# A change to a kernel

A Trainium2 kernel in raw Bass for eight cores. Each change is traced through the code before it is run; then its result is given, and at the end why.

## The inputs

From the reference program:

~~~python
kernel_name = 'mk_sandwich_d1_jaxref_1024_b598ff'
def setup_inputs(seed: int = 0):
    np.random.seed(seed)
    _w = jnp.asarray
    def _L0_attn_setup():
        import jax, jax.numpy as jnp
        import numpy as np
        B, N, E, H = (8, 2048, 1024, 16)
        D = E // H
        key = jax.random.key(seed)
        kx, kw1, kb1, kw2, kb2 = jax.random.split(key, 5)
        scale = 0.02
        return {'x': jax.random.normal(kx, (B, N, E), dtype=jnp.float32), 'Wqkv': jax.random.normal(kw1, (3 * E, E), dtype=jnp.float32) * scale, 'bqkv': jax.random.normal(kb1, (3 * E,), dtype=jnp.float32) * scale, 'Wo': jax.random.normal(kw2, (E, E), dtype=jnp.float32) * scale, 'bo': jax.random.normal(kb2, (E,), dtype=jnp.float32) * scale}
    _L0_attn_in = _L0_attn_setup()
    def _L0_ffn_setup():
        import jax, jax.numpy as jnp
        import numpy as np
        EPS = 1e-05
        def rmsnorm(x):
            return x * jax.lax.rsqrt(jnp.mean(x * x, axis=-1, keepdims=True) + EPS)
        def act_quant(x):
            scale = 127.0 / jnp.clip(jnp.max(jnp.abs(x), axis=-1, keepdims=True), 1e-05)
            q = jnp.clip(jnp.round(x * scale), -128.0, 127.0) / scale
            return x + jax.lax.stop_gradient(q - x)
        def weight_quant(w):
            scale = 1.0 / jnp.clip(jnp.mean(jnp.abs(w)), 1e-05)
            q = jnp.clip(jnp.round(w * scale), -1.0, 1.0) / scale
            return w + jax.lax.stop_gradient(q - w)
        def bitlinear(x, w, b):
            xq = act_quant(rmsnorm(x))
            wq = weight_quant(w)
            return jnp.einsum('bsd,fd->bsf', xq, wq) + b
        key = jax.random.key(seed)
        k0, k1, k2 = jax.random.split(key, 3)
        B, S, D, F = (2, 8192, 1024, 4096)
        x = jax.random.normal(k0, (B, S, D), dtype=jnp.float32)
        w1 = jax.random.normal(k1, (F, D), dtype=jnp.float32) * (1.0 / np.sqrt(D))
        b1 = jnp.zeros((F,), dtype=jnp.float32)
        w2 = jax.random.normal(k2, (D, F), dtype=jnp.float32) * (1.0 / np.sqrt(F))
        b2 = jnp.zeros((D,), dtype=jnp.float32)
        return {'x': x, 'w1': w1, 'b1': b1, 'w2': w2, 'b2': b2}
    _L0_ffn_in = _L0_ffn_setup()
    _d = {
        "L0_attn_x": _L0_attn_in["x"],
        "L0_attn_Wqkv": _L0_attn_in["Wqkv"],
        "L0_attn_bqkv": _L0_attn_in["bqkv"],
        "L0_attn_Wo": _L0_attn_in["Wo"],
        "L0_attn_bo": _L0_attn_in["bo"],
        "L0_ffn_w1": _L0_ffn_in["w1"],
        "L0_ffn_b1": _L0_ffn_in["b1"],
        "L0_ffn_w2": _L0_ffn_in["w2"],
        "L0_ffn_b2": _L0_ffn_in["b2"],
    }
    _x0 = _d["L0_attn_x"]
    _d["L0_attn_x"] = jax.random.normal(jax.random.fold_in(jax.random.key(seed), 1), (8, 8192, 1024), dtype=_x0.dtype)
    del _x0
    return _d
~~~

## The kernel

This version passes the check below. Parts that the changes do not touch are left out, as marked.

~~~python
import numpy as np
import ml_dtypes
from contextlib import ExitStack
import concourse.bass as bass
import concourse.mybir as mybir
from concourse.bass_utils import run_bass_kernel_spmd
F32 = mybir.dt.float32
F16 = mybir.dt.float16
BF16 = mybir.dt.bfloat16
FP8 = mybir.dt.float8e4
AX = mybir.AxisListType.X
ALU = mybir.AluOpType
ACT = mybir.ActivationFunctionType
E, H, D, FF = 1024, 16, 64, 4096
EPS = 1e-5
MAGIC = 1536.0
NST = 16
MEAN_SLOT = 25
LAG_V, LAG_S, LAG_O = 2, 4, 5
class Own:
    def __init__(self, eng, sem):
        self.eng, self.sem, self.n = eng, sem, 0
    def done(self, ins):
        self.n += 1
        ins.then_inc(self.sem, 1)
    def wait(self):
        self.eng.wait_ge(self.sem, self.n)
def build_program(nst=NST, mean_slot=MEAN_SLOT):
    s_len = 512 * nst
    nt = 4 * nst
# ... lines 31 to 33 left out
    def ext(name, shape, dt=F32):
        return nc.dram_tensor(name, shape, dt, kind="ExternalInput").ap()
# ... lines 36 to 42 left out
    db1 = ext("b1", [1, FF])
    dw2 = ext("w2T", [FF, E])
    db2 = ext("b2", [1, E])
    dqm = ext("qmask", [8, 128], BF16)
    dkm = ext("kmask", [8, 128], BF16)
    did = ext("ident", [128, 128], BF16)
    dout = nc.dram_tensor("out", [s_len, E], F32, kind="ExternalOutput").ap()
    vscr = nc.dram_tensor("vscr", [nt, 2, 64, E], BF16, kind="Internal").ap()
    oscr = nc.dram_tensor("oscr", [nst, 128, 8, 16, 32], BF16, kind="Internal").ap()
    w1scr = nc.dram_tensor("w1scr", [128, 4 * FF], BF16, kind="Internal").ap()
    w2scr = nc.dram_tensor("w2scr", [128, 16 * E], BF16, kind="Internal").ap()
    with ExitStack() as ctx:
        def tile(stack, name, shape, dt=F32):
            return stack.enter_context(nc.sbuf_tensor(name, shape, dt))
        nhalf = tile(ctx, "nhalf", [128, 4])
        idb = tile(ctx, "idb", [128, 128], BF16)
        mmag = tile(ctx, "mmag", [128, 1])
        pmag = tile(ctx, "pmag", [128, 1])
        m192 = tile(ctx, "m192", [128, 1])
        p192 = tile(ctx, "p192", [128, 1])
        wtot = tile(ctx, "wtot", [128, 2])
        wmean = tile(ctx, "wmean", [128, 2])
        wsc = tile(ctx, "wsc", [128, 2])
        wm127 = tile(ctx, "wm127", [128, 2])
        bny = tile(ctx, "bny", [128, 12])
        bnz = tile(ctx, "bnz", [128, 12])
        bnf = tile(ctx, "bnf", [128, 12])
        gm = tile(ctx, "gm", [128, 4])
        mvy = [tile(ctx, "mvy%d" % i, [128, 2]) for i in range(2)]
        mvz = [tile(ctx, "mvz%d" % i, [128, 2]) for i in range(2)]
        mvf = [tile(ctx, "mvf%d" % i, [128, 2]) for i in range(2)]
        cy = [tile(ctx, "cy%d" % i, [128, 1]) for i in range(6)]
        k2 = [tile(ctx, "k2_%d" % i, [128, 1]) for i in range(6)]
        two = tile(ctx, "two", [128, 18])
        ry, rz, ra, rf, rg, ssg, k1, ssh, gca = ([two[:, 2 * n + i:2 * n + i + 1] for i in range(2)] for n in range(9))
        pts = tile(ctx, "pts", [128, 8])
        pt = [pts[:, i:i + 1] for i in range(8)]
        sv = tile(ctx, "sv", [128, 10])
        cf, amx, mcl, rcl, cca, ccb, gmx, gcl, grc = (sv[:, i:i + 1] for i in range(9))
        with ExitStack() as actx:
            xs = [tile(actx, "xs%d" % i, [128, E]) for i in range(4)]
            wst = [tile(actx, "wst%d" % i, [128, 1024]) for i in range(3)]
            wr = tile(actx, "wr", [128, 1024], BF16)
            w8 = [tile(actx, "w8_%d" % i, [128, 1024], FP8) for i in range(2)]
            wq = tile(actx, "wq", [128, 8, 3 * E], BF16)
            tT = [tile(actx, "tT%d" % i, [128, 8, 512], BF16) for i in range(2)]
            tn = [tile(actx, "tn%d" % i, [128, E], BF16) for i in range(2)]
            qT, kT = [None, None], [None, None]
            for i in range(2):
                qT[i] = tile(actx, "qT%d" % i, [72, 64 * 128], BF16)
                kT[i] = tile(actx, "kT%d" % i, [72, 64 * 128], BF16)
            oT = [tile(actx, "oT%d" % i, [128, 8, 16, 32], BF16) for i in range(2)]
            vh = [tile(actx, "vh%d" % i, [128, 16, D], BF16) for i in range(4)]
            vn = [tile(actx, "vn%d" % i, [128, E], BF16) for i in range(2)]
            pT = tile(actx, "pT", [128, 16, 128], BF16)
            bvb = tile(actx, "bvb", [128, E])
            sc = tile(actx, "sc", [128, 16, 32])
            pn = tile(actx, "pn", [128, 16, 32], BF16)
            bqk = tile(actx, "bqk_sb", [128, 16])
            wacc = tile(actx, "wacc", [128, 64])
            bnx = tile(actx, "bnx", [128, 4, 12])
            mvx = tile(actx, "mvx", [128, 4, 2])
            vex = tile(actx, "vex", [128, 4])
# ... lines 106 to 110 left out
        with ExitStack() as bctx:
            wo = tile(bctx, "wo", [128, 8, E], BF16)
            ol = [tile(bctx, "ol%d" % i, [128, 8, 128], BF16) for i in range(3)]
            xb, zb = [None] * 2, [None] * 5
            xb[0] = tile(bctx, "xb0", [128, E])
            bob = tile(bctx, "bob", [128, E])
            uq = tile(bctx, "uq", [128, E], F16)
            w1 = tile(bctx, "w1", [128, 8, FF], FP8)
            yb = tile(bctx, "yb", [128, E])
            zb[0] = tile(bctx, "zb0", [128, E])
            zb[1] = tile(bctx, "zb1", [128, E])
            uT = [tile(bctx, "uT%d" % i, [128, 128, 8], BF16) for i in range(2)]
            ust = tile(bctx, "ust", [128, E], BF16)
            for i in range(2, 5):
                zb[i] = tile(bctx, "zb%d" % i, [128, E])
            xb[1] = tile(bctx, "xb1", [128, E])
            b2b = tile(bctx, "b2b", [128, E])
            b1b = tile(bctx, "b1b", [128, FF])
            hb = tile(bctx, "hb", [128, FF])
            w2 = tile(bctx, "w2", [128, 32, E], FP8)
            gT = [tile(bctx, "gT%d" % i, [128, 128, 32], BF16) for i in range(2)]
            gq = tile(bctx, "gq", [128, FF], F16)
            gsq = tile(bctx, "gsq", [128, FF], BF16)
            fb = [tile(bctx, "fb%d" % i, [128, E]) for i in range(2)]
        with ExitStack() as pa:
            pj = pa.enter_context(nc.psum_tensor("pj", [128, 3, 512], F32))
            pX = pa.enter_context(nc.psum_tensor("pX", [128, 8, 128], BF16))
            pS = pa.enter_context(nc.psum_tensor("pS", [128, 2, 512], F32))
            pO = pa.enter_context(nc.psum_tensor("pO", [128, 2, 512], F32))
        with ExitStack() as pb:
            pY = pb.enter_context(nc.psum_tensor("pY", [128, E], F32))
            pH = pb.enter_context(nc.psum_tensor("pH", [128, 2, 1024], F32))
            pF = pb.enter_context(nc.psum_tensor("pF", [128, E], F32))
        names = ["wqL%d" % i for i in range(6)]
        names += ["xF%d" % i for i in range(4)] + ["xL%d" % i for i in range(4)] + ["wL%d" % i for i in range(3)]
        names += ["idL", "vW0", "vW1", "w8S0", "w8S1", "cL", "woL", "mskL", "ptZ"]
        names += ["vR%d" % i for i in range(4)]
        names += ["mvR", "rsR", "tNm", "tX", "tE", "uqT", "uC", "uLs", "uLp", "pjR", "qkE", "vE", "sR", "dS", "eP", "nD", "tD", "avR",
                  "oE", "oF", "aA", "totR", "meanR", "mS", "wrR", "w8R", "onesR"]
        names += ["gcR", "gqT", "gQ"] + ["gL%d" % i for i in range(4)] + ["w1L", "w2L", "boL", "b1L", "b2L"] + ["oL%d" % i for i in range(3)]
        names += ["xbL0", "xbL1", "oSt0", "oSt1", "oStZ", "fRh"]
        names += ["yR", "hR", "fR", "yE", "hE", "fE", "gE", "zE", "dY", "dZ", "dF", "aZ", "sQ", "uR", "gR",
                  "oR", "pRy", "pRz", "pRg", "pRf", "vO", "gO", "sO"]
        SM = {}
        for name in names:
            SM[name] = ctx.enter_context(nc.semaphore(name))
        def w_src(q):
            if q < 32:
                r0 = 256 * (q // 8) + q // 4 % 2
                return dw1[r0:r0 + 255:2, 1024 * (q % 4):1024 * (q % 4) + 1024]
            r0 = 256 * ((q - 32) // 2) + q % 2
            return dw2[r0:r0 + 255:2, :]
        def w_dst(q):
            if q < 32:
                return w1scr[:, 512 * q:512 * q + 512]
            return w2scr[:, 512 * (q - 32):512 * (q - 32) + 512]
        def rows_out(j):
            r0 = 32 * (j // 4)
            return dout.rearrange("(h r) e -> h r e", h=16)[4 * (j % 4):4 * (j % 4) + 4, r0:r0 + 32, :]
        def x_pair(T):
            return dx[128 * T:128 * T + 128, :].rearrange("(r c p) e -> p c r e", r=8, c=8)
        def sync_prog(sp):
            def write_v(T):
                sp.wait_ge(SM["vE"], 2 * T + 2)
                for l in range(2):
                    sp.dma_start(out=vscr[T, l], in_=vn[T % 2][l:128:2, :]
                                 ).then_inc(SM["vW%d" % (T % 2)], 16)
            def read_v(T):
                sp.wait_ge(SM["vW%d" % (T % 2)], 32 * (T // 2 + 1))
                if T >= 4:
                    sp.wait_ge(SM["avR"], T - 3)
                for l in range(2):
                    sp.dma_start(out=vh[T % 4][l:128:2], in_=vscr[T, l].rearrange("(g t) (h d) -> (t h) g d", t=4, d=D)
                                 ).then_inc(SM["vR%d" % (T % 4)], 16)
            def flush_o(hb):
                sp.wait_ge(SM["oE"], 4 * hb + 4)
                sp.dma_start(out=oscr[hb], in_=oT[hb % 2][:]).then_inc(SM["oF"], 16)
# ... lines 188 to 193 left out
            def rows(t, j):
                r0 = 32 * (j // 4)
                return t.rearrange("(h r) e -> h r e", h=16)[4 * (j % 4):4 * (j % 4) + 4, r0:r0 + 32, :]
            def load_o(j):
                if j >= 3:
                    sp.wait_ge(SM["yR"], j - 2)
                sp.dma_start(out=ol[j % 3][:], in_=oscr[j // 4, :, :, 4 * (j % 4):4 * (j % 4) + 4, :].rearrange("p c h r -> p c (h r)")
                             ).then_inc(SM["oL%d" % (j % 3)], 16)
            def load_xb(j):
                if j >= 2:
                    sp.wait_ge(SM["zE"], j - 1)
                sp.dma_start(out=xb[j % 2][:], in_=rows(dx, j)).then_inc(SM["xbL%d" % (j % 2)], 16)
# ... lines 206 to 209 left out
            for s in range(nt + LAG_O):
                if 1 <= s <= nt:
                    write_v(s - 1)
                if 0 <= s - LAG_V < nt:
                    read_v(s - LAG_V)
                if s >= LAG_O + 4 and (s - LAG_O) % 4 == 0:
                    flush_o((s - LAG_O) // 4 - 1)
                if s == nt - 1:
# ... lines 218 to 245 left out
            def move_u(y):
                sp.wait_ge(SM["uqT"], y + 1)
                if y >= 2:
                    sp.wait_ge(SM["hR"], 4 * (y - 1))
                for b in range(4):
                    for j in range(2):
                        sp.dma_start(out=uT[y % 2][32 * b:32 * b + 32, 32 * j:32 * j + 32, :],
                                     in_=ust[32 * j:32 * j + 32, 256 * b:256 * b + 256]).then_inc(SM["uLs"], 16)
            for it in range(nt + 3):
                if it + 2 < nt:
                    load_xb(it + 2)
                if it + 3 < nt:
                    load_o(it + 3)
                q = it - 1
                if 0 <= q < nt:
                    if q == 0:
                        sp.wait_ge(SM["oF"], 16 * nst)
                    if q >= 2:
                        sp.wait_ge(SM["fR"], q - 1)
                    for b in range(4):
                        sp.wait_ge(SM["gqT"], 4 * q + b + 1)
                        for j in range(4 if q < nt - 1 else 2):
                            sp.dma_start(out=gT[q % 2][32 * b:32 * b + 32, 32 * j:32 * j + 32, :],
                                         in_=gsq[32 * j:32 * j + 32, 1024 * b:1024 * b + 1024]
                                         ).then_inc(SM["gL%d" % j], 16)
                if it + 1 < nt:
                    move_u(it + 1)
                a = it - 3
                if 0 <= a < nt - 1:
                    sp.wait_ge(SM["oR"], a + 1)
                    sp.dma_start(out=rows(dout, a), in_=fb[a % 2][:]).then_inc(SM["oSt%d" % (a % 2)], 16)
            for half in range(2):
                sp.wait_ge(SM["oR"], nt + half)
                for h in range(2):
                    sp.dma_start(out=rows(dout, nt - 1)[h, :, 512 * half:512 * half + 512],
                                 in_=fb[(nt - 1) % 2][32 * h:32 * h + 32, 512 * half:512 * half + 512]
                                 ).then_inc(SM["oStZ"], 16)
            sp.wait_ge(SM["oSt0"], 8 * nt)
            sp.wait_ge(SM["oSt1"], 8 * nt - 16)
            sp.wait_ge(SM["oStZ"], 128)
        def pool_prog(g):
            own = Own(g, SM["gO"])
            own.done(g.memset(nhalf[:], -0.5))
            def rstd(T):
                i = T % 4
                g.wait_ge(SM["mvR"], T + 1)
                own.done(g.tensor_scalar(vex[:, i:i + 1], mvx[:, i, 1:2], EPS, None, ALU.add))
                own.wait()
                g.tensor_tensor(rsx[:, i:i + 1], vex[:, i:i + 1], nhalf[:, 0:1], ALU.pow).then_inc(SM["rsR"], 1)
            def load_x(T):
                g.wait_ge(SM["tNm"], T - 3)
                for p in range(2):
                    g.dma_start(out=xs[T % 4][64 * p:64 * p + 64, :], in_=x_pair(T)[p]).then_inc(SM["xL%d" % (T % 4)], 16)
            def load_wq(c):
                g.dma_start(out=wq[:, :, 512 * c:512 * c + 512],
                            in_=dwq[:, 512 * c:512 * c + 512].rearrange("(a p) f -> p a f", p=128)
                            ).then_inc(SM["wqL%d" % c], 16)
            for c in (0, 4, 5, 1, 2, 3):
                load_wq(c)
            for T in range(4):
                rstd(T)
            for mt, src in ((qT[0], dqm), (kT[0], dkm), (qT[1], dqm), (kT[1], dkm)):
                g.dma_start(out=mt[64:72, :].rearrange("p (g q) -> p g q", g=64),
                            in_=src[:, None, :].broadcast_to([8, 64, 128])).then_inc(SM["mskL"], 16)
            for T in range(4, nt):
                rstd(T)
                if T >= 5 and T + 3 < nt:
                    load_x(T + 3)
            g.wait_ge(SM["tNm"], nt)
            g.dma_start(out=wo[:], in_=dwo.rearrange("(a p) f -> p a f", p=128)).then_inc(SM["woL"], 16)
            nh = nhalf[:, 0:1]
            for it in range(-1, nt + 3):
                a, b, y = it - 3, it, it + 1
                if 0 <= a < nt:
                    g.wait_ge(SM["dF"], a + 1)
                    own.done(g.tensor_scalar(pt[0][:], mvf[a % 2][:, 1:2], EPS, None, ALU.add))
                    own.wait()
                    g.tensor_tensor(rf[a % 2][:], pt[0][:], nh, ALU.pow).then_inc(SM["pRf"], 1)
                if y < nt:
                    g.wait_ge(SM["dY"], y + 1)
                    own.done(g.tensor_scalar(pt[1][:], mvy[y % 2][:, 1:2], EPS, None, ALU.add))
                    own.wait()
                    g.tensor_tensor(ry[y % 2][:], pt[1][:], nh, ALU.pow).then_inc(SM["pRy"], 1)
                    g.wait_ge(SM["dZ"], y + 1)
                    own.done(g.tensor_scalar(pt[2][:], mvz[y % 2][:, 1:2], EPS, None, ALU.add))
                    own.wait()
                    own.done(g.tensor_tensor(rz[y % 2][:], pt[2][:], nh, ALU.pow))
                    own.wait()
                    own.done(g.tensor_tensor(pt[3][:], mvz[y % 2][:, 1:2], rz[y % 2][:], ALU.mult))
                    own.wait()
                    own.done(g.tensor_tensor(pt[4][:], pt[3][:], rz[y % 2][:], ALU.mult))
                    own.wait()
                    own.done(g.tensor_scalar(pt[5][:], pt[4][:], EPS, None, ALU.add))
                    own.wait()
                    own.done(g.tensor_tensor(pt[6][:], pt[5][:], nh, ALU.pow))
                    own.wait()
                    g.tensor_tensor(ra[y % 2][:], pt[6][:], rz[y % 2][:], ALU.mult).then_inc(SM["pRz"], 1)
                    g.wait_ge(SM["uqT"], y + 1)
                    if y >= 2:
# ... lines 345 to 349 left out
                if 0 <= b < nt:
                    g.wait_ge(SM["sQ"], 2 * b + 2)
                    own.done(g.tensor_scalar(pt[7][:], ssg[b % 2][:], ssh[b % 2][:], EPS, ALU.add, ALU.add))
                    own.wait()
                    g.tensor_tensor(rg[b % 2][:], pt[7][:], nh, ALU.pow).then_inc(SM["pRg"], 1)
        def tensor_prog(t):
            def turn(T):
                t.wait_ge(SM["tNm"], T + 1)
                if T >= 1:
                    t.wait_ge(SM["tE"], T)
                for et in range(8):
                    ins = t.transpose(pX[:, et, :], tn[T % 2][:, 128 * et:128 * et + 128], idb[:])
                ins.then_inc(SM["tX"], 1)
            def bank_free(n):
                if n >= 3:
                    s, u = divmod(n - 3, 6)
                    if u < 4:
                        t.wait_ge(SM["qkE"], 4 * s + u + 1)
                    else:
                        t.wait_ge(SM["vE"], 2 * s + u - 3)
            def proj_qk(s, u):
# ... lines 371 to 373 left out
                if k == 0:
                    t.wait_ge(SM["tE"], 4 * st + 4)
                if st == 0 and u == 0:
                    t.wait_ge(SM["wqL%d" % i], 16)
                bank_free(n)
# ... lines 379 to 382 left out
            def proj_v(s, half):
                st, i = divmod(s, 4)
                n = 6 * s + 4 + half
                if s == 0:
                    t.wait_ge(SM["wqL%d" % (4 + half)], 16)
                bank_free(n)
                for et in range(8):
                    ins = t.matmul(pj[:, n % 3, :], tT[st % 2][:, et, 128 * i:128 * i + 128],
                                   wq[:, et, 2 * E + 512 * half:2 * E + 512 * half + 512],
                                   start=(et == 0), stop=(et == 7))
                ins.then_inc(SM["pjR"], 1)
# ... lines 394 to 408 left out
            def attend(T):
                t.wait_ge(SM["tD"], T + 1)
                t.wait_ge(SM["vR%d" % (T % 4)], 32 * (T // 4 + 1))
                t.wait_ge(SM["oE"], T)
                for c in range(8):
                    for p in range(2):
                        g = 8 * p + c
                        ins = t.matmul(pO[64 * p:64 * p + 64, c // 4, 128 * (c % 4):128 * (c % 4) + 128],
                                       vh[T % 4][:, g, :], pT[:, g, :], start=True, stop=True)
                ins.then_inc(SM["avR"], 1)
            def proj_y(y):
                t.wait_ge(SM["oL%d" % (y % 3)], 16 * (y // 3 + 1))
                if y >= 1:
                    t.wait_ge(SM["yE"], y)
                for half in range(2):
                    for et in range(8):
                        ins = t.matmul(pY[:, 512 * half:512 * half + 512], ol[y % 3][:, et, :],
                                       wo[:, et, 512 * half:512 * half + 512],
                                       start=(et == 0), stop=(et == 7))
                ins.then_inc(SM["yR"], 1)
# ... lines 429 to 460 left out
            t.wait_ge(SM["dS"], nt)
            for it in range(nt + 3):
                b, c = it, it - 2
                for ch in range(4):
                    if 0 <= b < nt:
# ... lines 466 to 478 left out
                    if 0 <= c < nt:
# ... lines 480 to 486 left out
                        if c == nt - 1:
# ... lines 488 to 492 left out
                            if ch == 1:
                                ins.then_inc(SM["fRh"], 1)
                            if ch == 3:
                                ins.then_inc(SM["fR"], 1)
# ... lines 497 to 502 left out
                        if ch == 3:
                            ins.then_inc(SM["fR"], 1)
                if it + 2 < nt:
                    proj_y(it + 2)
        def scalar_prog(s):
            own = Own(s, SM["sO"])
            def evac_qk(sl, u):
# ... lines 510 to 513 left out
                if n == 0:
                    s.wait_ge(SM["cL"], 32)
                if k == 0 and st >= 2:
                    s.wait_ge(SM["sR"], 4 * (st - 1))
                dst = (qT if k < 8 else kT)[st % 2]
                view = dst[0:64, :].rearrange("p (n h l) -> p n h l", h=16, l=2)
                h0 = 2 * (k % 8)
                src = pj[:, n % 3, :].rearrange("p (n l) -> p n l", l=2)
                s.activation(view[:, :, h0, :], src[0:64], ACT.Identity, bias=bqk[0:64, k:k + 1])
                s.activation(view[:, :, h0 + 1, :], src[64:128], ACT.Identity,
                             bias=bqk[64:128, k:k + 1]).then_inc(SM["qkE"], 1)
            def expo(T):
                s.wait_ge(SM["dS"], T + 1)
                s.activation(sc[:], sc[:], ACT.Exp, scale=0.03125).then_inc(SM["eP"], 1)
            def load_w(q):
                s.dma_start(out=wst[q % 3][:], in_=w_src(q % 64)).then_inc(SM["wL%d" % (q % 3)], 16)
            def prep(q):
# ... lines 531 to 540 left out
                else:
# ... lines 542 to 544 left out
                        s.wait_ge(SM["aA"], 64)
                    else:
                        s.wait_ge(SM["w8R"], k)
                        s.dma_start(out=w_dst(k - 1), in_=w8[(k - 1) % 2][:].bitcast(BF16)).then_inc(SM["w8S%d" % ((k - 1) % 2)], 16)
                    s.activation(wr[:], wst[q % 3][:], ACT.Identity, bias=p192[:, 0:1],
                                 scale=wsc[:, col:col + 1]).then_inc(SM["wrR"], 1)
                    s.wait_ge(SM["wrR"], k + 1)
                    if k >= 2:
                        s.wait_ge(SM["w8S%d" % (k % 2)], 16 * (k // 2))
                    s.activation(w8[k % 2][:], wr[:], ACT.Sign, bias=m192[:, 0:1],
                                 saturate=False).then_inc(SM["w8R"], 1)
                    if k == 63:
                        s.wait_ge(SM["w8R"], 64)
                        s.dma_start(out=w_dst(63), in_=w8[1][:].bitcast(BF16)).then_inc(SM["w8S1"], 16)
                if q + 2 < 128:
                    load_w(q + 2)
            def evac_t(T):
                s.wait_ge(SM["tX"], T + 1)
                if T >= 8 and T % 4 == 0:
                    s.wait_ge(SM["pjR"], 24 * (T // 4 - 1))
                s.activation(tT[(T // 4) % 2][:, :, 128 * (T % 4):128 * (T % 4) + 128], pX[:],
                             ACT.Copy).then_inc(SM["tE"], 1)
            def center_u(y):
                s.wait_ge(SM["uLs"], 128 * (y + 1))
                s.wait_ge(SM["uLp"], 128 * (y + 1))
                s.activation(uT[y % 2][:], uT[y % 2][:].bitcast(F16), ACT.Identity,
                             bias=mmag[:, 0:1]).then_inc(SM["uC"], 1)
            def center_g(q, j):
                s.wait_ge(SM["gL%d" % j], 64 * (q + 1))
                part = gT[q % 2][:, 32 * j:32 * j + 32, :]
                s.activation(part, part.bitcast(F16), ACT.Identity, bias=mmag[:, 0:1]).then_inc(SM["gQ"], 1)
            def square(b, lo, hi, acc):
                s.wait_ge(SM["gE"], 4 * b + hi // 1024)
                if b >= 1:
                    s.wait_ge(SM["gqT"], 4 * b)
                s.activation(gq[:, lo:hi].bitcast(BF16), hb[:, lo:hi], ACT.Square, scale=1.0 / 64.0,
                             accum_out=acc[:]).then_inc(SM["sQ"], 1)
            def quant_g(b, j):
                if j == 0:
                    s.wait_ge(SM["sQ"], 2 * b + 2)
                    s.wait_ge(SM["gcR"], b + 1)
                src = hb[:].rearrange("p (k b f) -> p k b f", b=4, f=64)[:, :, j, :]
                dst = gq[:].rearrange("p (k b f) -> p k b f", b=4, f=64)[:, :, j, :]
                s.activation(dst, src, ACT.Identity, bias=pmag[:, 0:1],
                             scale=gca[b % 2][:, 0:1]).then_inc(SM["gR"], 1)
            def abs_z(y):
                s.wait_ge(SM["dZ"], y + 1)
                s.activation(yb[:], zb[y % 5][:], ACT.Abs, bias=mvz[y % 2][:, 0:1],
                             scale=-1.0).then_inc(SM["aZ"], 1)
            def evac_o(T):
                hb2, i = divmod(T, 4)
                s.wait_ge(SM["avR"], T + 1)
                if i == 0:
                    s.wait_ge(SM["oF"], 16 * (hb2 - 1))
                for bank in range(2):
                    dst = oT[hb2 % 2][:, 4 * bank:4 * bank + 4, :, 8 * i:8 * i + 8]
                    for l in range(2):
                        ins = s.activation(dst[:, :, :, l::2].rearrange("p c h t -> p c t h"),
                                           pO[:, bank, :].rearrange("p (c t h l) -> p c t h l", c=4, t=4, l=2)[:, :, :, :, l],
                                           ACT.Copy)
                ins.then_inc(SM["oE"], 1)
            def preps(sl):
                if sl < mean_slot:
                    return min(64, 3 * max(sl - 3, 0))
                return 64 + min(64, 64 * (sl - mean_slot) // (nt - 1 - mean_slot))
            for T in range(4):
                evac_t(T)
            for sl in range(nt + LAG_O):
                todo = list(range(preps(sl), preps(sl + 1)))
                if 0 <= sl - LAG_S < nt:
                    expo(sl - LAG_S)
                if nt <= sl < nt + LAG_O:
                    evac_o(sl - LAG_O)
                if sl == nt + 1:
                    abs_z(0)
                if sl == nt + LAG_O - 1:
                    center_u(0)
                for u in range(4):
                    if sl < nt:
                        evac_qk(sl, u)
                    if u == 1 and sl + 4 < nt:
                        evac_t(sl + 4)
                    if u == 0 and len(todo) > 2:
                        prep(todo.pop(0))
                for q in todo:
                    prep(q)
            s.wait_ge(SM["avR"], nt)
            s.wait_ge(SM["vW0"], 16 * nt)
            s.wait_ge(SM["vW1"], 16 * nt)
            for it in range(nt + 3):
                b, y, q = it, it + 1, it - 1
                for c in range(4):
                    if 0 <= b < nt:
                        s.wait_ge(SM["hE"], 4 * b + c + 1)
                        s.activation(hb[:, 1024 * c:1024 * c + 1024], hb[:, 1024 * c:1024 * c + 1024],
                                     ACT.Gelu).then_inc(SM["gE"], 1)
                    if c == 0 and y < nt:
                        abs_z(y)
                    if c == 2 and 0 <= b < nt:
                        square(b, 0, 2048, ssg[b % 2])
                    if 0 <= q < nt and c == 2:
                        center_g(q, 0)
                        center_g(q, 1)
                    if 0 <= q < nt and c == 3:
                        center_g(q, 2)
                if 0 <= b < nt:
                    square(b, 2048, FF, ssh[b % 2])
                if y < nt:
                    center_u(y)
                if 0 <= q < nt:
                    center_g(q, 3)
                if 0 <= b < nt:
                    for j in range(4):
                        quant_g(b, j)
                if b == nt - 1:
                    for j in range(4):
                        s.wait_ge(SM["gqT"], 4 * b + j + 1)
                        for i in range(2, 4):
                            s.dma_start(out=gT[b % 2][32 * j:32 * j + 32, 32 * i:32 * i + 32, :],
                                        in_=gsq[32 * i:32 * i + 32, 1024 * j:1024 * j + 1024]
                                        ).then_inc(SM["gL%d" % i], 16)
            for half in range(2):
                s.wait_ge(SM["oR"], nt + half)
                for h in range(2, 4):
                    s.dma_start(out=rows_out(nt - 1)[h, :, 512 * half:512 * half + 512],
                                in_=fb[(nt - 1) % 2][32 * h:32 * h + 32, 512 * half:512 * half + 512]
                                ).then_inc(SM["oStZ"], 16)
        def vector_prog(v):
            own = Own(v, SM["vO"])
            own.done(v.memset(ones[:], 1.0))
            own.done(v.memset(m192[:], -192.0))
            own.done(v.memset(p192[:], 192.0))
            own.done(v.memset(mmag[:], -MAGIC))
            own.done(v.memset(pmag[:], MAGIC))
            own.done(v.memset(pT[:], 0.0))
            def ln_stats(T):
                i = T % 4
                if T < 8:
                    v.wait_ge(SM["xF%d" % i], 32 * (T // 4 + 1))
                else:
                    v.wait_ge(SM["xL%d" % i], 32 * (T // 4 - 1))
                own.done(v.bn_stats(bnx[:, i, 0:6], xs[i][:, 0:512]))
                own.done(v.bn_stats(bnx[:, i, 6:12], xs[i][:, 512:1024]))
                own.wait()
                v.bn_aggr(mvx[:, i, :], bnx[:, i, :]).then_inc(SM["mvR"], 1)
            def ln_norm(T):
                i = T % 4
                v.wait_ge(SM["rsR"], T + 1)
                if T >= 2:
                    v.wait_ge(SM["tX"], T - 1)
                v.tensor_scalar(tn[T % 2][:], xs[i][:], mvx[:, i, 0:1], rsx[:, i:i + 1],
                                ALU.subtract, ALU.mult).then_inc(SM["tNm"], 1)
            def evac_v(T, half):
                n = 6 * T + 4 + half
                v.wait_ge(SM["pjR"], n + 1)
                if T == 0 and half == 0:
                    v.wait_ge(SM["cL"], 32)
                if half == 0 and T >= 2:
                    v.wait_ge(SM["vW%d" % (T % 2)], 32 * (T // 2))
                v.tensor_tensor(vn[T % 2][:, 512 * half:512 * half + 512], pj[:, n % 3, :],
                                bvb[:, 512 * half:512 * half + 512], ALU.add).then_inc(SM["vE"], 1)
            def soft_a(T):
                v.wait_ge(SM["sR"], T + 1)
                raw = pS[:, T % 2, :].rearrange("p (g k) -> p g k", k=32)
                own.done(v.tensor_reduce(smx[:], raw, AX, ALU.max))
                own.wait()
                if T >= 1:
                    v.wait_ge(SM["nD"], T)
                v.tensor_tensor(sc[:], raw, smx[:, :, None].broadcast_to([128, 16, 32]),
                                ALU.subtract).then_inc(SM["dS"], 1)
            def soft_b(T):
                v.wait_ge(SM["eP"], T + 1)
                own.done(v.tensor_reduce(ssum[:], sc[:], AX, ALU.add))
                own.wait()
                own.done(v.reciprocal(srec[:], ssum[:]))
# ... lines 720 to 722 left out
                v.tensor_tensor(pn[:], sc[:],
                                srec[:, :, None].broadcast_to([128, 16, 32]), ALU.mult).then_inc(SM["nD"], 1)
                v.wait_ge(SM["nD"], T + 1)
                if T >= 1:
# ... lines 727 to 730 left out
            def evac_o(T):
                hb, i = divmod(T, 4)
                v.wait_ge(SM["avR"], T + 1)
                if i == 0 and hb >= 2:
                    v.wait_ge(SM["oF"], 16 * (hb - 1))
                for bank in range(2):
                    dst = oT[hb % 2][:, 4 * bank:4 * bank + 4, :, 8 * i:8 * i + 8]
                    ins = v.tensor_copy(dst.rearrange("p c h (t l) -> p c t h l", l=2),
                                        pO[:, bank, :].rearrange("p (c t h l) -> p c t h l", c=4, t=4, l=2))
                ins.then_inc(SM["oE"], 1)
            def f_evac(a):
                v.wait_ge(SM["fR"], a + 1)
                if a == 0:
                    v.wait_ge(SM["b2L"], 16)
                if a >= 2:
                    v.wait_ge(SM["oSt%d" % (a % 2)], 16 * (a // 2))
                v.scalar_tensor_tensor(fb[a % 2][:], pF[:], k2[a % 6][:, 0:1], b2b[:],
                                       ALU.mult, ALU.add).then_inc(SM["fE"], 1)
                v.wait_ge(SM["fE"], a + 1)
                own.done(v.bn_stats(bnf[:, 0:6], fb[a % 2][:, 0:512]))
                own.done(v.bn_stats(bnf[:, 6:12], fb[a % 2][:, 512:1024]))
                own.wait()
                v.bn_aggr(mvf[a % 2][:], bnf[:]).then_inc(SM["dF"], 1)
            def f_last(a):
                f, m, r = fb[a % 2], mvf[a % 2], rf[a % 2]
                v.wait_ge(SM["oSt%d" % (a % 2)], 16 * (a // 2))
                for half in range(2):
                    v.wait_ge(SM["fRh" if half == 0 else "fR"], 1 if half == 0 else a + 1)
                    cols = slice(512 * half, 512 * half + 512)
                    own.done(v.scalar_tensor_tensor(f[:, cols], pF[:, cols], k2[a % 6][:, 0:1], b2b[:, cols],
                                                    ALU.mult, ALU.add))
                    own.wait()
                    own.done(v.bn_stats(bnf[:, 6 * half:6 * half + 6], f[:, cols]))
                own.wait()
                v.bn_aggr(m[:], bnf[:]).then_inc(SM["dF"], 1)
                v.wait_ge(SM["pRf"], a + 1)
                own.done(v.scalar_tensor_tensor(cf[:], m[:, 0:1], r[:, 0:1], cy[a % 6][:], ALU.mult, ALU.add))
                for half in range(2):
                    cols = slice(512 * half, 512 * half + 512)
                    own.done(v.scalar_tensor_tensor(f[:, cols], f[:, cols], r[:, 0:1], zb[a % 5][:, cols],
                                                    ALU.mult, ALU.add))
                    own.wait()
                    v.tensor_scalar(f[:, cols], f[:, cols], cf[:, 0:1], None, ALU.subtract).then_inc(SM["oR"], 1)
            def y_add(y):
                v.wait_ge(SM["yR"], y + 1)
                if y >= 1:
                    v.wait_ge(SM["aZ"], y)
                v.tensor_tensor(yb[:], pY[:], bob[:], ALU.add).then_inc(SM["yE"], 1)
                v.wait_ge(SM["yE"], y + 1)
                own.done(v.bn_stats(bny[:, 0:6], yb[:, 0:512]))
                own.done(v.bn_stats(bny[:, 6:12], yb[:, 512:1024]))
                own.wait()
                v.bn_aggr(mvy[y % 2][:], bny[:]).then_inc(SM["dY"], 1)
            def out_row(a):
                v.wait_ge(SM["pRf"], a + 1)
                own.done(v.scalar_tensor_tensor(cf[:], mvf[a % 2][:, 0:1], rf[a % 2][:, 0:1], cy[a % 6][:],
                                                ALU.mult, ALU.add))
                own.done(v.scalar_tensor_tensor(fb[a % 2][:], fb[a % 2][:], rf[a % 2][:, 0:1], zb[a % 5][:],
                                                ALU.mult, ALU.add))
                own.wait()
                v.tensor_scalar(fb[a % 2][:], fb[a % 2][:], cf[:, 0:1], None,
                                ALU.subtract).then_inc(SM["oR"], 1)
            def z_row(y):
                v.wait_ge(SM["pRy"], y + 1)
                v.wait_ge(SM["xbL%d" % (y % 2)], 16 * (y // 2 + 1))
                own.done(v.tensor_tensor(cy[y % 6][:], mvy[y % 2][:, 0:1], ry[y % 2][:], ALU.mult))
                v.scalar_tensor_tensor(zb[y % 5][:], yb[:], ry[y % 2][:, 0:1], xb[y % 2][:],
                                       ALU.mult, ALU.add).then_inc(SM["zE"], 1)
            def z_stats(y):
                v.wait_ge(SM["zE"], y + 1)
                own.done(v.bn_stats(bnz[:, 0:6], zb[y % 5][:, 0:512]))
                own.done(v.bn_stats(bnz[:, 6:12], zb[y % 5][:, 512:1024]))
                own.wait()
                v.bn_aggr(mvz[y % 2][:], bnz[:]).then_inc(SM["dZ"], 1)
            def u_quant(y):
                v.wait_ge(SM["aZ"], y + 1)
                own.done(v.tensor_reduce(amx[:], yb[:], AX, ALU.max))
                own.wait()
                v.wait_ge(SM["pRz"], y + 1)
                own.done(v.tensor_scalar(mcl[:], amx[:], ra[y % 2][:, 0:1], 1e-5, ALU.mult, ALU.max))
                own.wait()
                own.done(v.reciprocal(rcl[:], mcl[:]))
                own.done(v.tensor_scalar(k1[y % 2][:], mcl[:], wm127[:, 0:1], None, ALU.mult))
                own.wait()
                own.done(v.scalar_tensor_tensor(cca[:], ra[y % 2][:], 127.0, rcl[:], ALU.mult, ALU.mult))
                own.wait()
                own.done(v.scalar_tensor_tensor(ccb[:], mvz[y % 2][:, 0:1], -1.0, cca[:], ALU.mult, ALU.mult))
                own.wait()
                own.done(v.tensor_scalar(ccb[:], ccb[:], MAGIC, None, ALU.add))
                own.wait()
                if y >= 1:
                    v.wait_ge(SM["uqT"], y)
                v.tensor_scalar(uq[:], zb[y % 5][:], cca[:, 0:1], ccb[:, 0:1],
                                ALU.mult, ALU.add).then_inc(SM["uR"], 1)
            def u_turn(y):
                v.wait_ge(SM["uR"], y + 1)
                if y >= 1:
                    v.wait_ge(SM["uLs"], 128 * y)
                    v.wait_ge(SM["uLp"], 128 * y)
                v.transpose(ust[:].bitcast(F32).rearrange("p (b t k) -> p b k t", b=4, t=32),
                            uq[:].bitcast(F32).rearrange("p (k b i) -> p b k i", b=4, i=32)).then_inc(SM["uqT"], 1)
            def h_evac(b, c):
                n = 4 * b + c
                v.wait_ge(SM["hR"], n + 1)
                if n == 0:
                    v.wait_ge(SM["b1L"], 16)
                if c == 0 and b >= 1:
                    v.wait_ge(SM["gR"], 4 * b)
                v.scalar_tensor_tensor(hb[:, 1024 * c:1024 * c + 1024], pH[:, n % 2, :], k1[b % 2][:, 0:1],
                                       b1b[:, 1024 * c:1024 * c + 1024], ALU.mult, ALU.add).then_inc(SM["hE"], 1)
            def g_max(b, c):
                v.wait_ge(SM["gE"], 4 * b + c + 1)
                own.done(v.tensor_reduce(gm[:, c:c + 1], hb[:, 1024 * c:1024 * c + 1024], AX, ALU.max,
                                         apply_absolute_value=True))
            def g_scale(b):
                own.wait()
                own.done(v.tensor_reduce(gmx[:], gm[:], AX, ALU.max))
                own.wait()
                v.wait_ge(SM["pRg"], b + 1)
                own.done(v.tensor_scalar(gcl[:], gmx[:], rg[b % 2][:, 0:1], 1e-5, ALU.mult, ALU.max))
                own.wait()
                own.done(v.reciprocal(grc[:], gcl[:]))
                own.done(v.tensor_scalar(k2[b % 6][:], gcl[:], wm127[:, 1:2], None, ALU.mult))
                own.wait()
                v.scalar_tensor_tensor(gca[b % 2][:], rg[b % 2][:], 127.0, grc[:],
                                       ALU.mult, ALU.mult).then_inc(SM["gcR"], 1)
            def g_turn(b, j):
                v.wait_ge(SM["gR"], 4 * b + j + 1)
                if j == 0 and b >= 1:
                    for i in range(4):
                        v.wait_ge(SM["gL%d" % i], 64 * b)
                v.transpose(gsq[:].bitcast(F32).rearrange("p (b t k) -> p b k t", b=4, t=32)[:, j],
                            gq[:].bitcast(F32).rearrange("p (k b i) -> p b k i", b=4, i=32)[:, j]
                            ).then_inc(SM["gqT"], 1)
# ... lines 865 to 871 left out
            for s in range(nt + LAG_O):
                if s == mean_slot:
                    v.wait_ge(SM["aA"], 64)
                    own.done(v.tensor_reduce(wtot[:, 0:1], wacc[:, 0:32], AX, ALU.add))
                    v.tensor_reduce(wtot[:, 1:2], wacc[:, 32:64], AX, ALU.add).then_inc(SM["totR"], 1)
                    v.wait_ge(SM["meanR"], 1)
                    own.done(v.tensor_scalar(wmean[:], pO[:, 0, 0:2], 1.0 / (FF * E), 1e-5, ALU.mult, ALU.max))
                    own.wait()
                    own.done(v.tensor_scalar(wm127[:], wmean[:], 1.0 / 127.0, None, ALU.mult))
                    v.reciprocal(wsc[:], wmean[:]).then_inc(SM["mS"], 1)
                if 1 <= s <= nt:
# ... lines 883 to 910 left out
            v.wait_ge(SM["vE"], 2 * nt)
            for it in range(nt + 3):
                a, b, y = it - 3, it, it + 1
                if 0 <= a < nt - 1:
                    f_evac(a)
                if 0 <= it - 1 < nt:
                    g_scale(it - 1)
                if 2 <= y < nt:
                    y_add(y)
                if 0 <= it - 1 < nt:
                    g_turn(it - 1, 0)
                    g_turn(it - 1, 1)
                if 0 <= b < nt:
                    h_evac(b, 0)
                if y < nt:
                    z_row(y)
                    z_stats(y)
                if 0 <= it - 1 < nt:
                    g_turn(it - 1, 2)
                    g_turn(it - 1, 3)
                if 0 <= b < nt:
                    g_max(b, 0)
# ... lines 933 to 953 left out
def _masks():
    q = np.zeros((8, 128), dtype=ml_dtypes.bfloat16)
    k = np.zeros((8, 128), dtype=ml_dtypes.bfloat16)
    for c in range(8):
        own = (np.arange(128) // 32 * 2 + np.arange(128) % 2) == c
        q[c, own] = 1
        k[c, :] = -1e15
        k[c, own] = 0
    return q, k
def layout(Wqkv, bqkv, Wo, bo, w1, b1, w2, b2):
    f = lambda a: np.ascontiguousarray(np.asarray(a, np.float32))
    qm, km = _masks()
    bqkv = f(bqkv)
    return dict(
        wqT=f(np.asarray(Wqkv).T), bqk=f(bqkv[:2 * E].reshape(16, 128).T), bv=f(bqkv[2 * E:].reshape(1, -1)),
        ident=np.eye(128, dtype=ml_dtypes.bfloat16),
        woT=f(np.asarray(Wo).T), bo=f(bo).reshape(1, -1), w1T=f(np.asarray(w1).T), b1=f(b1).reshape(1, -1),
        w2T=f(np.asarray(w2).T), b2=f(b2).reshape(1, -1), qmask=qm, kmask=km)
def kernel(L0_attn_x, L0_attn_Wqkv, L0_attn_bqkv, L0_attn_Wo, L0_attn_bo,
           L0_ffn_w1, L0_ffn_b1, L0_ffn_w2, L0_ffn_b2):
    x = np.ascontiguousarray(np.asarray(L0_attn_x, dtype=np.float32))
    nc = build_program()
    base = layout(L0_attn_Wqkv, L0_attn_bqkv, L0_attn_Wo, L0_attn_bo,
                  L0_ffn_w1, L0_ffn_b1, L0_ffn_w2, L0_ffn_b2)
    in_maps = [dict(base, x=np.ascontiguousarray(x[c])) for c in range(8)]
    res = run_bass_kernel_spmd(nc, in_maps, core_ids=list(range(8)))
    return np.stack([np.asarray(r["out"], dtype=np.float32) for r in res.results], axis=0)
~~~

## The check

Each version is built for the chip and then run in the instruction-level simulator with its race detector on. The run must end, and the outputs must be finite and agree with the reference within bounds. A version can fail by a data race, a semaphore race, a deadlock, NaN or inf, wrong values, a read of memory that it has not written, or a refusal by the build. The simulator fills memory that was never written with NaN and refuses most reads of bytes that still belong to an earlier tile. The race detector takes semaphore waits and drains, with what follows from them, as order. Queue order serves between TensorE's matmuls and transposes, except in the row-tile case below; on another engine it does not order a compute instruction's write after an earlier compute instruction's read, whatever the distance. It also counts as data races, when nothing orders them, two engines on one PSUM bank and 32-partition quadrant, reads included; two matmuls from different row tiles of one tiling mode into one bank and quadrant; and two Pool instructions in which different Q7 cores both read or both write the same 16 partitions, the cores being counted from each operand's start partition. A wait on an engine's compute instruction covers its earlier compute instructions. Most reads of SBUF or PSUM bytes last written under another tensor's name are refused, padding included.

## Change 1, to the kernel above

~~~diff
--- before.py
+++ after.py
@@ -71,6 +71,7 @@
         mvy = [tile(ctx, "mvy%d" % i, [128, 2]) for i in range(2)]
         mvz = [tile(ctx, "mvz%d" % i, [128, 2]) for i in range(2)]
         mvf = [tile(ctx, "mvf%d" % i, [128, 2]) for i in range(2)]
+        ncf = [tile(ctx, "ncf%d" % i, [128, 1]) for i in range(2)]
         cy = [tile(ctx, "cy%d" % i, [128, 1]) for i in range(6)]
         k2 = [tile(ctx, "k2_%d" % i, [128, 1]) for i in range(6)]
         two = tile(ctx, "two", [128, 18])
@@ -148,7 +149,7 @@
         names += ["mvR", "rsR", "tNm", "tX", "tE", "uqT", "uC", "uLs", "uLp", "pjR", "qkE", "vE", "sR", "dS", "eP", "nD", "tD", "avR",
                   "oE", "oF", "aA", "totR", "meanR", "mS", "wrR", "w8R", "onesR"]
         names += ["gcR", "gqT", "gQ"] + ["gL%d" % i for i in range(4)] + ["w1L", "w2L", "boL", "b1L", "b2L"] + ["oL%d" % i for i in range(3)]
-        names += ["xbL0", "xbL1", "oSt0", "oSt1", "oStZ", "fRh"]
+        names += ["oA", "oZ", "xbL0", "xbL1", "oSt0", "oSt1", "oStZ", "fRh"]
         names += ["yR", "hR", "fR", "yE", "hE", "fE", "gE", "zE", "dY", "dZ", "dF", "aZ", "sQ", "uR", "gR",
                   "oR", "pRy", "pRz", "pRg", "pRf", "vO", "gO", "sO"]
         SM = {}
@@ -275,7 +276,7 @@
                     sp.wait_ge(SM["oR"], a + 1)
                     sp.dma_start(out=rows(dout, a), in_=fb[a % 2][:]).then_inc(SM["oSt%d" % (a % 2)], 16)
             for half in range(2):
-                sp.wait_ge(SM["oR"], nt + half)
+                sp.wait_ge(SM["oZ"], half + 1)
                 for h in range(2):
                     sp.dma_start(out=rows(dout, nt - 1)[h, :, 512 * half:512 * half + 512],
                                  in_=fb[(nt - 1) % 2][32 * h:32 * h + 32, 512 * half:512 * half + 512]
@@ -573,6 +574,9 @@
                 s.wait_ge(SM["gL%d" % j], 64 * (q + 1))
                 part = gT[q % 2][:, 32 * j:32 * j + 32, :]
                 s.activation(part, part.bitcast(F16), ACT.Identity, bias=mmag[:, 0:1]).then_inc(SM["gQ"], 1)
+            def out_last(a):
+                s.wait_ge(SM["oA"], a + 1)
+                s.activation(fb[a % 2][:], fb[a % 2][:], ACT.Identity, bias=ncf[a % 2][:, 0:1]).then_inc(SM["oR"], 1)
             def square(b, lo, hi, acc):
                 s.wait_ge(SM["gE"], 4 * b + hi // 1024)
                 if b >= 1:
@@ -642,6 +646,10 @@
                         abs_z(y)
                     if c == 2 and 0 <= b < nt:
                         square(b, 0, 2048, ssg[b % 2])
+                    if c == 1 and 0 <= it - 3 < nt - 1:
+                        out_last(it - 3)
+                    if c == 2 and y < nt:
+                        center_u(y)
                     if 0 <= q < nt and c == 2:
                         center_g(q, 0)
                         center_g(q, 1)
@@ -649,8 +657,6 @@
                         center_g(q, 2)
                 if 0 <= b < nt:
                     square(b, 2048, FF, ssh[b % 2])
-                if y < nt:
-                    center_u(y)
                 if 0 <= q < nt:
                     center_g(q, 3)
                 if 0 <= b < nt:
@@ -664,7 +670,7 @@
                                         in_=gsq[32 * i:32 * i + 32, 1024 * j:1024 * j + 1024]
                                         ).then_inc(SM["gL%d" % i], 16)
             for half in range(2):
-                s.wait_ge(SM["oR"], nt + half)
+                s.wait_ge(SM["oZ"], half + 1)
                 for h in range(2, 4):
                     s.dma_start(out=rows_out(nt - 1)[h, :, 512 * half:512 * half + 512],
                                 in_=fb[(nt - 1) % 2][32 * h:32 * h + 32, 512 * half:512 * half + 512]
@@ -770,7 +776,7 @@
                     own.done(v.scalar_tensor_tensor(f[:, cols], f[:, cols], r[:, 0:1], zb[a % 5][:, cols],
                                                     ALU.mult, ALU.add))
                     own.wait()
-                    v.tensor_scalar(f[:, cols], f[:, cols], cf[:, 0:1], None, ALU.subtract).then_inc(SM["oR"], 1)
+                    v.tensor_scalar(f[:, cols], f[:, cols], cf[:, 0:1], None, ALU.subtract).then_inc(SM["oZ"], 1)
             def y_add(y):
                 v.wait_ge(SM["yR"], y + 1)
                 if y >= 1:
@@ -785,11 +791,13 @@
                 v.wait_ge(SM["pRf"], a + 1)
                 own.done(v.scalar_tensor_tensor(cf[:], mvf[a % 2][:, 0:1], rf[a % 2][:, 0:1], cy[a % 6][:],
                                                 ALU.mult, ALU.add))
-                own.done(v.scalar_tensor_tensor(fb[a % 2][:], fb[a % 2][:], rf[a % 2][:, 0:1], zb[a % 5][:],
-                                                ALU.mult, ALU.add))
-                own.wait()
-                v.tensor_scalar(fb[a % 2][:], fb[a % 2][:], cf[:, 0:1], None,
-                                ALU.subtract).then_inc(SM["oR"], 1)
+                own.wait()
+                if a >= 2:
+                    v.wait_ge(SM["oR"], a - 1)
+                own.done(v.tensor_scalar(ncf[a % 2][:], cf[:], -1.0, None, ALU.mult))
+                own.wait()
+                v.scalar_tensor_tensor(fb[a % 2][:], fb[a % 2][:], rf[a % 2][:, 0:1], zb[a % 5][:],
+                                       ALU.mult, ALU.add).then_inc(SM["oA"], 1)
             def z_row(y):
                 v.wait_ge(SM["pRy"], y + 1)
                 v.wait_ge(SM["xbL%d" % (y % 2)], 16 * (y // 2 + 1))
~~~

### Trace

1. Hunks in order, with nst = 16, nt = 64.
 - Two [128, 1] fp32 tiles `ncf0`, `ncf1` are added in `ctx`.
 - Semaphores `oA` and `oZ` are added.
 - The sync tail waits on `oZ` half + 1 in place of `oR` nt + half.
 - ScalarE gains `out_last(a)`, which adds a bias to `fb[a % 2]` in place and increments `oR`.
 - In ScalarE's main loop, `out_last(it - 3)` goes in at c == 1 and `center_u(y)` moves to c == 2, before `center_g(q, 0)` and the last Gelu.
 - The ScalarE tail waits on `oZ`.
 - `f_last` increments `oZ`.
 - `out_row` writes `ncf`, multiplies into `fb` and increments `oA`; its subtract is removed, and the `own.wait()` after the multiply goes with it.

2. Space. The bctx tiles in KiB: wo 16, ol 6, xb 8, bob 4, uq 2, w1 32, yb 4, zb 20, uT 4, ust 2, b2b 4, b1b 16, hb 16, w2 32, gT 16, gq 8, gsq 8, fb 8. The sum is 206 KiB = 210944 bytes. The printed ctx tiles hold 720 bytes, and `ncf` adds 8. Against about 208 KiB = 212992, 211672 bytes are used. If each small tile were rounded to 32 bytes, ctx would be about 1536 + 64, giving 212544, still below. Lines 31-33 and 106-110 are hidden. Both actx and bctx lie after ctx and shift together, so their overlap is unchanged.

3. Operands. `s.activation(fb[a % 2][:], fb[a % 2][:], ACT.Identity, bias=ncf[a % 2][:, 0:1])` takes fp32 SBUF operands and a per-partition bias, which the Trainium skill's ScalarE page allows. The result is fb - cf, as before. The `ncf` multiply by -1.0 is an ordinary tensor_scalar on [128, 1].

4. Who writes `ncf` before `out_last` reads it? `own.done(v.tensor_scalar(ncf...))`, then `own.wait()`, then the multiply that raises `oA`. `s.wait_ge(SM["oA"], a + 1)` therefore covers both `ncf` and `fb`. `cf` is complete before the `ncf` instruction by the first `own.wait()`, and the second lets the next row overwrite `cf`.

5. Is `ncf` overwritten early? For a = 2, VectorE waits `oR` >= 1, meaning `out_last(0)` is done; for a = 3, `oR` >= 2; for a = 62, `oR` >= 61, which is `out_last(60)`. Each is the last reader of the same slot. `f_last` does not use `ncf`. The count is exact.

6. Stores and `fb` reuse. `oR` now rises on ScalarE for a = 0..62, 63 times. Sync waits `oR` >= a + 1 for a = 0..62, which matches. `f_evac(2)` waits `oSt0` >= 16, the store of row 0, which followed `oR` >= 1, so the ScalarE write is covered. `f_last(63)` waits `oSt1` >= 16 * 31; odd rows 1..61 give 31 stores. The last store halves wait `oZ` 1 and 2, and `f_last` raises it twice, from one engine. Final waits: `oSt0` 512 (32 even rows), `oSt1` 496, `oStZ` 8 stores = 128.

7. The removed `own.wait()` used to complete the read of `zb[a % 5]`. Does `z_row(a + 5)` now race with that read? `out_row(a)` runs at it = a + 3 and `z_row(a + 5)` at it = a + 4. Between them lies `y_add(a + 5)`, with its `own.wait()` on bn_stats issued after the multiply; a wait on an engine's compute instruction covers its earlier compute instructions. That orders the write. `rf[a % 2]` is rewritten by Pool after `dF` a + 3; that bn_aggr also follows an `own.wait()` later than the multiply. `mvf[a % 2]` is rewritten by the same bn_aggr, and its reader, the `cf` instruction, was waited for at once.

8. Does `center_u` lose an order by moving? It keeps its waits, `uLs` and `uLp` 128 * (y + 1). Both moves into `uT[y % 2]` are done then, and the printed sync move waits `hR` 4 * (y - 1), so TensorE's readers of that slot are done too. Pool's matching lines are partly hidden. Consumers go by `uC`, whose count per y does not change: y = 0 before the loop, y = 1..63 at it = 0..62.

9. Can the new ScalarE waits close a cycle? At it = 10: Gelu 0, abs_z(11), Gelu 1, out_last(7), Gelu 2, square, center_u(11), center_g(9, 0..2), Gelu 3. `out_last(7)` needs `out_row(7)`, whose inputs are `dF` 8 and `pRf` 8. `f_evac(7)` heads VectorE's iteration 10, and Pool serves `dF` first. `center_u(11)` needs `u_turn(11)`, which needs `aZ` 12 (raised after Gelu 0) and `pRz` 12. Neither depends on the second square. Pool moves its half before it waits `sQ` 22. Sync's move follows `gqT` 40 and `fR` 8, both raised without ScalarE's later work of this trip.

10. The remaining condition is VectorE order. `out_row(a)` must precede `g_max(b, 2)`, since Gelu 2 comes after `out_last`; `u_turn(y)` must precede `g_max(b, 3)`, since Gelu 3 comes after `center_u`. Those calls lie in lines 933-953, which are left out. The printed part, down to `g_max(b, 0)`, contains no conflict.

11. First and last trips. At it = 0..2 there is no `out_last`. At it = 63 ScalarE ends by waiting `gqT` 253..256 for its DMAs; VectorE raises those at it = 64 after `f_evac(61)`, which waits `oSt1` >= 480, i.e. odd rows to 59, and `out_last(59)` ran at it = 62. Then `out_last(61)` and `out_last(62)` follow at it = 64 and 65. At it = 65 `f_evac(62)` needs `oSt0` 496, rows to 60, and `out_last(60)` ran at it = 63. After the loop `f_last` needs the store of row 61, raised by `out_last(61)`. The tail drains.

12. Weighing. Every data edge printed is closed. The riskiest new access is ScalarE's in-place write of `fb`; it is closed by `oA` before it, and by `oR` and the `oSt` waits after it. The open risk is a deadlock from the hidden VectorE order in step 10; no printed line shows that cycle. The forecast is a pass, with deadlock as the main alternative.

Verdict before the run: it passes the check (chance of passing: 71 in 100).

### Result

The version passed the check.

## Why change 1 passed

A near version failed with a semaphore race:

~~~text
SemaphoreRace: DVE (I-37138) increments semaphore 194:oR from 63 to 64 and is not ordered after SP (I-2906)'s wait for it >= 63, which can be met by Activation (I-29064) (incremented it to 63) and also by this update: on hardware the wait may pass after either.
~~~

From that version to this one:

~~~diff
--- before.py
+++ after.py
@@ -150,5 +150,5 @@
                   "oE", "oF", "aA", "totR", "meanR", "mS", "wrR", "w8R", "onesR"]
         names += ["gcR", "gqT", "gQ"] + ["gL%d" % i for i in range(4)] + ["w1L", "w2L", "boL", "b1L", "b2L"] + ["oL%d" % i for i in range(3)]
-        names += ["oA", "xbL0", "xbL1", "oSt0", "oSt1", "oStZ", "fRh"]
+        names += ["oA", "oZ", "xbL0", "xbL1", "oSt0", "oSt1", "oStZ", "fRh"]
         names += ["yR", "hR", "fR", "yE", "hE", "fE", "gE", "zE", "dY", "dZ", "dF", "aZ", "sQ", "uR", "gR",
                   "oR", "pRy", "pRz", "pRg", "pRf", "vO", "gO", "sO"]
@@ -277,5 +277,5 @@
                     sp.dma_start(out=rows(dout, a), in_=fb[a % 2][:]).then_inc(SM["oSt%d" % (a % 2)], 16)
             for half in range(2):
-                sp.wait_ge(SM["oR"], nt + half)
+                sp.wait_ge(SM["oZ"], half + 1)
                 for h in range(2):
                     sp.dma_start(out=rows(dout, nt - 1)[h, :, 512 * half:512 * half + 512],
@@ -671,5 +671,5 @@
                                         ).then_inc(SM["gL%d" % i], 16)
             for half in range(2):
-                s.wait_ge(SM["oR"], nt + half)
+                s.wait_ge(SM["oZ"], half + 1)
                 for h in range(2, 4):
                     s.dma_start(out=rows_out(nt - 1)[h, :, 512 * half:512 * half + 512],
@@ -777,5 +777,5 @@
                                                     ALU.mult, ALU.add))
                     own.wait()
-                    v.tensor_scalar(f[:, cols], f[:, cols], cf[:, 0:1], None, ALU.subtract).then_inc(SM["oR"], 1)
+                    v.tensor_scalar(f[:, cols], f[:, cols], cf[:, 0:1], None, ALU.subtract).then_inc(SM["oZ"], 1)
             def y_add(y):
                 v.wait_ge(SM["yR"], y + 1)
~~~

The place most easily broken is the meaning of `oR`. The change moves the finished-row signal for rows 0..62 from VectorE to ScalarE's `out_last`, while row 63 still finishes on VectorE in `f_last`. What keeps it right is `.then_inc(SM["oZ"], 1)` in `f_last`, with both tails waiting `SM["oZ"], half + 1`: each of these two semaphores has one incrementing engine.

The near version left `f_last` on `oR`. Its message names DVE raising `oR` from 63 to 64, unordered after SP's wait for >= 63, which Activation met. That wait is the `a + 1` of row 62. `f_last` waits `oSt1` >= 496, which implies the store of row 61 and hence `oR` 62. Nothing printed there waits for `out_last(62)`, so a VectorE increment could supply the 63rd count and row 62 could be stored before its bias is added (on a chip: not run).

In the kernel before the change every `oR` increment came from VectorE in order, so no second engine could meet the wait. The rule comes from the message: a wait that can be met by one engine's increment must not also be satisfiable by an unordered increment from another engine in its place. The bytes of `fb` for rows 0..62 are ordered by `oA`, `oR` and the `oSt` waits.

The trace in hindsight. The forecast was right. Step 6 decided it: `oR` rises 63 times on ScalarE, and `f_last` raises `oZ` twice "from one engine". It did not ask what a shared counter would do.

Step 9 is false in "center_g(9, 0..2), Gelu 3": only `center_g(9, 0)` and `center_g(9, 1)` precede Gelu 3; `center_g(9, 2)` follows it at c == 3. The argument survives.

Step 10 rested on left-out VectorE lines; the pass settles its deadlock doubt in the simulator. Steps 7 and 11 also place `out_row` and `f_last` by calls not printed, and steps 8 and 9 rest on Pool's partly hidden move. Step 2's space doubt is settled by the build.

To carry over. When part of a stream's completion signal moves to another engine, list every increment of that semaphore by engine, and check that no wait can be met by the other engine's unordered increment in place of one it counts; separate semaphores close it here.
